# A change to a kernel

A Trainium2 kernel in Tile for eight cores. Each change is traced through the code before it is run; then its result is given, and at the end why.

## The inputs

From the reference program:

~~~python
kernel_name = 'mk_prb_d1_jaxref_r2_8f5806'
_drawn_inputs = setup_float32
def setup_float32(seed: int=0):
    np.random.seed(seed)
    _w = jnp.asarray
    def _L0_attn_setup():
        import jax, jax.numpy as jnp
        import numpy as np
        D_MODEL = 512
        N_HEADS = 64
        D_HEAD = D_MODEL // N_HEADS
        B = 2
        S = 1024
        def _xavier(key, fan):
            lim = np.sqrt(6.0 / (2 * fan)).astype(np.float32)
            return jax.random.uniform(key, (fan, fan), dtype=jnp.float32, minval=-lim, maxval=lim)
        key = jax.random.key(0)
        ks = jax.random.split(key, 9)
        blim = 1.0 / np.sqrt(D_MODEL)
        def bias(k):
            return jax.random.uniform(k, (D_MODEL,), dtype=jnp.float32, minval=-blim, maxval=blim)
        return {'x': jax.random.normal(ks[0], (B, S, D_MODEL), dtype=jnp.float32), 'Wq': _xavier(ks[1], D_MODEL), 'bq': bias(ks[2]), 'Wk': _xavier(ks[3], D_MODEL), 'bk': bias(ks[4]), 'Wv': _xavier(ks[5], D_MODEL), 'bv': bias(ks[6]), 'Wo': _xavier(ks[7], D_MODEL), 'bo': jnp.zeros((D_MODEL,), dtype=jnp.float32), 'beta': jnp.zeros((1,), dtype=jnp.float32)}
    _L0_attn_in = _L0_attn_setup()
    def _L0_ffn_setup():
        import jax, jax.numpy as jnp
        import numpy as np
        FP8_MAX = 448.0
        key = jax.random.key(0)
        k_x, k_w, k_b = jax.random.split(key, 3)
        B, S, IN, OUT = (4, 4096, 512, 512)
        x = jax.random.normal(k_x, (B, S, IN), dtype=jnp.float32)
        w_fp32 = jax.random.normal(k_w, (OUT, IN), dtype=jnp.float32)
        weight_fp8 = w_fp32.astype(jnp.float8_e4m3fn).astype(jnp.float32)
        bias = jax.random.normal(k_b, (OUT,), dtype=jnp.float32)
        input_scale = jnp.ones((1,), dtype=jnp.float32)
        weight_scale = jnp.ones((1,), dtype=jnp.float32)
        return {'x': x, 'weight_fp8': weight_fp8, 'bias': bias, 'input_scale': input_scale, 'weight_scale': weight_scale}
    _L0_ffn_in = _L0_ffn_setup()
    _d = {'L0_attn_x': _L0_attn_in['x'], 'L0_attn_Wq': _L0_attn_in['Wq'], 'L0_attn_bq': _L0_attn_in['bq'], 'L0_attn_Wk': _L0_attn_in['Wk'], 'L0_attn_bk': _L0_attn_in['bk'], 'L0_attn_Wv': _L0_attn_in['Wv'], 'L0_attn_bv': _L0_attn_in['bv'], 'L0_attn_Wo': _L0_attn_in['Wo'], 'L0_attn_bo': _L0_attn_in['bo'], 'L0_attn_beta': _L0_attn_in['beta'], 'L0_ffn_weight_fp8': _L0_ffn_in['weight_fp8'], 'L0_ffn_bias': _L0_ffn_in['bias'], 'L0_ffn_input_scale': _L0_ffn_in['input_scale'], 'L0_ffn_weight_scale': _L0_ffn_in['weight_scale']}
    _x0 = _d['L0_attn_x']
    _d['L0_attn_x'] = jax.random.normal(jax.random.fold_in(jax.random.key(0), 1), (4, 2048, 512), dtype=_x0.dtype)
    del _x0
    return _d
def setup_float32(seed=0):
    import zlib
    import numpy as np
    out = dict(_drawn_inputs(seed))
    spreads = {'L0_attn_bo': (0.0, 0.8)}
    factors = {'L0_attn_Wq': 8.0,
     'L0_attn_bq': 24.819,
     'L0_attn_Wk': 8.0,
     'L0_attn_bk': 27.858,
     'L0_attn_Wv': 8.0,
     'L0_attn_bv': 8.0,
     'L0_attn_Wo': 8.0}
    for name, (base, spread) in spreads.items():
        noise = np.random.default_rng([zlib.crc32(name.encode()), seed]).standard_normal(out[name].shape)
        drawn = base * np.exp(spread * noise) if base else spread * noise
        out[name] = jnp.asarray(drawn.astype(out[name].dtype))
    for name, factor in factors.items():
        out[name] = (out[name] * factor).astype(out[name].dtype)
    return out
def setup_inputs():
    return {k: jnp.asarray(v).astype(jnp.bfloat16) for k, v in setup_float32(0).items()}
~~~

## The kernel

This version passes the check below.

~~~python
import ml_dtypes
import numpy as np
import concourse.bass as bass
from concourse import mybir
from concourse.libnrt import (
    PhysicalAddress,
    get_dma_mask_from_physical,
    logical_to_physical_core_id,
)
BF = mybir.dt.bfloat16
F32 = mybir.dt.float32
OP = mybir.AluOpType
AF = mybir.ActivationFunctionType
ET = mybir.EngineType
AX = mybir.AxisListType
U16 = mybir.dt.uint16
def input_shard_spec():
    return {"L0_attn_x": (("core_a", "core_b"), "hbm", None)}
def _consts():
    p = np.arange(128)
    t = np.zeros((128, 748), np.float32)
    head = (p[:, None] // 8) % 4
    t[:, 0:4] = head == np.arange(4)[None]
    t[:, 4:76] = (p[:, None] // 8) % 8 == (np.arange(72) // 9)[None]
    t[:, 76:108] = np.arange(32)[None] >= (p[:, None] % 32)
    t[:, 108:236] = np.eye(128)
    t[:, 236:748] = -1.0 * ((p[:, None] % 64) == (np.arange(512) // 8)[None])
    return t.astype(ml_dtypes.bfloat16)
def _peer(arm, rank):
    core = arm.logical - arm.logical % 8 + rank
    phys = logical_to_physical_core_id(core, arm.node_id_4)
    pa = PhysicalAddress.from_phys(phys, node_id=arm.node_id_4)
    return pa, get_dma_mask_from_physical(arm.pa.phys, pa.phys)
def _mask_between(arm, src, dst):
    base = arm.logical - arm.logical % 8
    s = logical_to_physical_core_id(base + src, arm.node_id_4)
    d = logical_to_physical_core_id(base + dst, arm.node_id_4)
    return get_dma_mask_from_physical(s, d)
def kernel(tc, ins, outs):
    from contextlib import ExitStack
    nc = tc.nc
    x = ins["L0_attn_x"]
    W = {n: ins["L0_attn_W" + n] for n in "qkvo"}
    W["f"] = ins["L0_ffn_weight_fp8"]
    out = outs[0]
    NB = 8
    V, A, G, PE = nc.vector, nc.scalar, nc.gpsimd, nc.tensor
    def bc(ap, shape):
        return ap.broadcast_to(shape)
    es = ExitStack()
    with es:
        P1 = es.enter_context(tc.tile_pool(name="p1", bufs=1))
        Q2 = es.enter_context(tc.tile_pool(name="q2", bufs=2))
        PT = es.enter_context(tc.tile_pool(name="pt", bufs=1, space=bass.MemoryType.PSUM))
        PW = es.enter_context(tc.tile_pool(name="pw", bufs=1, space=bass.MemoryType.PSUM))
        PX = es.enter_context(tc.tile_pool(name="px", bufs=1, space=bass.MemoryType.PSUM))
        PS = es.enter_context(tc.tile_pool(name="ps", bufs=3, space=bass.MemoryType.PSUM))
        PO = es.enter_context(tc.tile_pool(name="po", bufs=1, space=bass.MemoryType.PSUM))
        ph1 = ExitStack()
        R1 = ph1.enter_context(tc.tile_pool(name="r1", bufs=1))
        R2 = ph1.enter_context(tc.tile_pool(name="r2", bufs=2))
        R3 = ph1.enter_context(tc.tile_pool(name="r3", bufs=3))
        es.enter_context(tc.manual_schedule())
        x_sb = P1.tile([128, NB, 512], BF, name="x_sb")
        xr = x.rearrange("o (b p) d -> p (o b) d", p=128)
        WT = {n: P1.tile([128, 4, 512], BF, name="wt_" + n) for n in "kqvfo"}
        def load_x(eng, b, n):
            eng.dma_start(x_sb[:, b : b + n, :], xr[:, b : b + n, :])
        def load_w(n):
            nc.sync.dma_start_transpose(WT[n][:], W[n][:, :])
        load_x(nc.sync, 0, 1)
        load_w("k")
        load_x(A, 1, 1)
        table = nc.inline_tensor(_consts(), name="ctab")
        cst = P1.tile([128, 748], BF, name="cst")
        nc.sync.dma_start(cst[:], table[:])
        load_w("q")
        load_x(nc.sync, 4, 2)
        load_x(nc.sync, 6, 2)
        load_w("v")
        mask4 = P1.tile([128, 4], F32, name="mask4")
        smask = cst[:, 4:76]
        causal = cst[:, 76:108]
        ident = cst[:, 108:236]
        headneg = cst[:, 236:748]
        warm = P1.tile([128, 1], F32, name="warm")
        ones = P1.tile([1, 128], BF, name="ones")
        mhalf = P1.tile([128, 2], F32, name="mhalf")
        zero = P1.tile([128, 512], BF, name="zero")
        V.memset(warm[:], 0.0)
        V.memset(zero[:], 0.0)
        V.memset(ones[:], 1.0)
        V.memset(mhalf[:], -0.5)
        first = P1.tile([1, 128], BF, name="first")
        V.memset(first[:], 0.0)
        V.memset(first[:, 0:1], -1.0)
        A.activation(warm[:], warm[:], AF.Exp)
        load_x(A, 2, 2)
        idle = PW.tile([128, 512], F32, name="w")
        def spin(n):
            for _ in range(n):
                PE.matmul(idle[:], zero[:, 0:128], zero[:], start=True, stop=True)
        rows = R1.tile([1, 3, 512], BF, name="rows")
        for i, n in enumerate("kqv"):
            G.dma_start(rows[:, i, :], ins["L0_attn_b" + n][:].unsqueeze(0))
        scal = P1.tile([128, 4], BF, name="scal")
        for i, n in enumerate(("L0_attn_beta", "L0_ffn_input_scale", "L0_ffn_weight_scale")):
            G.dma_start(scal[:, i : i + 1], ins[n][:].unsqueeze(0).broadcast_to([128, 1]))
        be = P1.tile([128, 1], F32, name="be")
        sw = P1.tile([128, 1], F32, name="sw")
        rin = P1.tile([128, 1], F32, name="rin")
        rbc = R1.tile([128, 2, 512], BF, name="rbc")
        crow = P1.tile([128, 512], F32, name="crow")
        vbd = [P1.tile([128, 2, 4, 4, 144], BF, name=f"vbd{i}") for i in range(2)]
        carry = P1.tile([128, 4, 72], BF, name="carry")
        csend = P1.tile([128, 4, 72], BF, name="csend")
        out_sb = x_sb
        mv = P1.tile([128, NB, 2], F32, name="mv")
        st6 = P1.tile([128, NB, 6], F32, name="st6")
        pk = P1.tile([128, NB, 2], F32, name="pk")
        pky = P1.tile([128, NB, 2], F32, name="pky")
        vep = P1.tile([128, NB], F32, name="vep")
        MAG = float(1.5 * 2 ** 14)
        xnT, xqT, qT, kT, xns, xqs = {}, {}, {}, {}, {}, {}
        def stats(b):
            V.bn_stats(st6[:, b, :], x_sb[:, b, :])
            V.bn_aggr(mv[:, b, :], st6[:, b, :])
        def scales(b):
            bs = slice(b, b + 2)
            V.tensor_scalar(vep[:, bs], mv[:, bs, 1], 1e-5, None, OP.add)
            G.tensor_tensor(pk[:, bs, 0], vep[:, bs], mhalf[:], OP.pow)
        def offsets(b):
            bs = slice(b, b + 2)
            V.scalar_tensor_tensor(pk[:, bs, 1], mv[:, bs, 0], -1.0, pk[:, bs, 0], OP.mult, OP.mult)
        def center(b):
            A.activation(xns[b // 2][:, b % 2, :], x_sb[:, b, :], AF.Identity, bias=pk[:, b, 1:2], scale=pk[:, b, 0:1])
            G.memset(xns[b // 2][:, b % 2, 0:1], 1.0)
        def new_xn(pr):
            xns[pr] = R2.tile([128, 2, 512], BF, name="xn")
            xnT[pr] = R3.tile([128, 2, 4, 128], BF, name="xnT")
        def flip_xn(pr):
            nc.sync.dma_start_transpose(xnT[pr][:].rearrange("p b k t -> p (b k) t"), xns[pr][:].rearrange("p b d -> p (b d)"))
        ys = {}
        def quant(b):
            ys[b] = R2.tile([128, 512], F32, name="y")
            A.activation(ys[b][:], x_sb[:, b, :], AF.Identity, bias=pky[:, b, 1:2], scale=pky[:, b, 0:1])
        def quant2(b):
            pr, j = b // 2, b % 2
            if j == 0:
                xqs[pr] = R2.tile([128, 2, 512], BF, name="xq")
            xq = xqs[pr][:, j, :]
            hi = ys[b][:].bitcast(U16).rearrange("p (n two) -> p n two", two=2)[:, :, 1]
            V.tensor_scalar(xq.bitcast(U16), hi, 8.0, None, OP.add)
            V.tensor_scalar(xq.bitcast(U16), xq.bitcast(U16), 0xFFF0, None, OP.bitwise_and)
            V.tensor_scalar(xq, xq, MAG, MAG, OP.add, OP.subtract)
            V.tensor_scalar(xq, xq, 448.0, -448.0, OP.min, OP.max)
            if j:
                flip_to(xqT, xqs, "xqT", pr, (0, 1))
        wbs, fps = {}, {}
        def fold_row(n):
            fps[n] = PS.tile([128, 512], F32, name="s")
            PE.matmul(fps[n][:], ones[:], WT[n][0:1, 0, :], start=True, stop=True, skip_group_check=True)
            wbs[n] = R2.tile([128, 512], BF, name="wb")
            A.copy(wbs[n][:], fps[n][:])
        def fold_bias(i, n):
            PE.matmul(fps[n][:], first[:], rows[:, i, :], start=False, stop=True, skip_group_check=True)
        def fold_sub(n):
            for k in range(1, 4):
                V.tensor_tensor(WT[n][:, k, :], WT[n][:, k, :], wbs[n][:], OP.subtract)
            V.tensor_tensor(WT[n][:, 0, :], WT[n][:, 0, :], fps[n][:], OP.subtract)
        v_sb = P1.tile([128, NB, 4, 16, 9], BF, name="v_sb")
        sall = P1.tile([128, NB, 4, 4, 72], BF, name="sall")
        acc = PO.tile([128, 2, 512], F32, name="o")
        run = acc[:, 0, 0:288].rearrange("p (g e) -> p g e", e=72)
        acx = PX.tile([128, 512], F32, name="x")
        loc = [a[:, 0:432].rearrange("p (g j e) -> p g j e", g=2, j=3) for a in (acc[:, 1, :], acx[:])]
        kx, qx, kps, qps, ms, mTs, zs = {}, {}, {}, {}, {}, {}, {}
        def proj(n, b):
            ps = PS.tile([128, 512], F32, name="s")
            for k in (1, 2, 3, 0):
                PE.matmul(ps[:], xnT[b // 2][:, b % 2, k, :], WT[n][:, k, :], start=(k == 1), stop=(k == 0), skip_group_check=True)
            return ps
        def peak_k(b):
            ms[b] = R3.tile([128, 128], BF, name="m")
            V.tensor_reduce(ms[b][:, 0:64], kps[b][:].rearrange("p (h d) -> p h d", d=8), AX.X, OP.max)
        def peak_q(b):
            V.tensor_reduce(ms[b][:, 64:128], qps[b][:].rearrange("p (h d) -> p h d", d=8), AX.X, OP.max)
        def turn(b):
            mps = PT.tile([128, 128], BF, name="t")
            PE.transpose(mps[:], ms[b][:], ident)
            mTs[b] = R3.tile([128, 128], BF, name="mT")
            A.copy(mTs[b][:], mps[:])
        def expo(b):
            pr, j = b // 2, b % 2
            if j == 0:
                kx[pr] = R3.tile([128, 2, 512], BF, name="kx")
                qx[pr] = R2.tile([128, 2, 512], BF, name="qx")
            PE.matmul(kps[b][:], mTs[b][0:64, :], headneg[0:64, :], start=False, stop=True, skip_group_check=True)
            PE.matmul(qps[b][:], mTs[b][64:128, :], headneg[64:128, :], start=False, stop=True, skip_group_check=True)
            A.activation(kx[pr][:, j, :], kps[b][:], AF.Exp, scale=be[:])
        def expo_q(b):
            pr, j = b // 2, b % 2
            A.activation(qx[pr][:, j, :], qps[b][:], AF.Exp, scale=be[:])
        def sums(b):
            pr, j = b // 2, b % 2
            k3 = kx[pr][:, j, :].rearrange("p (h d) -> p h d", d=8)
            if b == NB - 1:
                zs[b] = R2.tile([128, 16, 4], F32, name="z1")
                V.tensor_reduce(zs[b][:].rearrange("p a h -> p (a h)"), k3, AX.X, OP.add)
                return
            z4 = R2.tile([128, 64, 4], F32, name="z4")
            z2 = R2.tile([128, 64, 2], F32, name="z2")
            zs[b] = R2.tile([128, 16, 4], F32, name="z1")
            G.tensor_tensor(z4[:], k3[:, :, 0:4], k3[:, :, 4:8], OP.add)
            G.tensor_tensor(z2[:], z4[:, :, 0:2], z4[:, :, 2:4], OP.add)
            G.tensor_tensor(zs[b][:].rearrange("p a h -> p (a h)"), z2[:, :, 0], z2[:, :, 1], OP.add)
        def invert(b):
            with nc.allow_low_precision(reason="one weight per key, in numerator and denominator alike"):
                V.reciprocal(v_sb[:, b, :, :, 8], zs[b][:].rearrange("p a h -> p h a"))
        vps = {}
        def project_v(b, ks):
            if ks[0] == 1:
                vps[b] = PW.tile([128, 64, 8], F32, name="w")
            for k in ks:
                PE.matmul(vps[b][:].rearrange("p (h a) d -> p h a d", h=4), xnT[b // 2][:, b % 2, k, :], WT["v"][:, k, :].rearrange("p (a h d) -> p h a d", h=4, d=8), start=(k == 1), stop=(k == 0))
        def values(b):
            vv = v_sb[:, b, :, :, :].rearrange("p h a e -> p (h a) e")
            V.tensor_tensor(vv[:, :, 0:8], vps[b][:], bc(vv[:, :, 8:9], [128, 64, 8]), OP.mult)
        def states(b):
            pr, jb = b // 2, b % 2
            for j in (3, 0, 1, 2) if b == NB - 1 else range(4):
                n = 32 * j + 32
                for g in range(4):
                    for u in range(2):
                        a = 4 * g + 2 * u
                        rr = slice(64 * u, 64 * u + 64)
                        dst = loc[g // 2][rr, g % 2, j, :] if j < 3 else run[rr, g, :]
                        st = (j == 0 and g % 2 == 0) if j < 3 else (b == 0 and g == 0)
                        PE.matmul(dst.rearrange("p (i h e) -> p i h e", i=2, h=4), kx[pr][0:n, jb, 32 * a : 32 * a + 64], v_sb[0:n, b, :, a : a + 2, :].rearrange("p h i e -> p i h e"), start=st, stop=True, skip_group_check=True)
        def keep(b):
            A.copy(sall[:, b + 1, :, 3, :] if b < NB - 1 else csend[:], run)
            for gp in range(2):
                A.copy(sall[:, b, 2 * gp : 2 * gp + 2, 0:3, :], loc[gp])
        def flip_to(d, s, nm, pr, js):
            if 0 in js:
                d[pr] = P1.tile([128, 2, 4, 128], BF, name=f"{nm}{pr}")
            sl = slice(js[0], js[-1] + 1)
            nc.sync.dma_start_transpose(d[pr][:, sl, :, :].rearrange("p b k t -> p (b k) t"), s[pr][:, sl, :].rearrange("p b d -> p (b d)"))
        def flip(b):
            pr, j = b // 2, b % 2
            if pr < 3 and j == 0:
                return
            js = (j,) if pr == 3 else (0, 1)
            flip_to(kT, kx, "kT", pr, js)
            flip_to(qT, qx, "qT", pr, js)
        PD = es.enter_context(tc.tile_pool(name="pd", bufs=1, space=bass.MemoryType.DRAM))
        vd = [PD.tile([256, 576], BF, name=f"vd{i}") for i in range(4)]
        def drain(pr):
            nc.sync.dma_start(vd[pr][:].rearrange("(b p) f -> p b f", p=128), v_sb[:, 2 * pr : 2 * pr + 2, :, :, :].rearrange("p b h a e -> p b (h a e)"))
        def fill(pr):
            t = vbd[pr % 2]
            for h in range(4):
                nc.sync.dma_start(
                    t[32 * h : 32 * h + 32, :, :, h, :].rearrange("p b j f -> p (b j) f"),
                    vd[pr][:].rearrange("(q s) (h f) -> h s q f", s=32, f=144)[h],
                )
        pts, kbds = {}, {}
        def widen(b):
            pr, pj = b // 2, b % 2
            kbds[b] = Q2.tile([128, 16, 4, 32], BF, name="kbd")
            for h in range(4):
                src = kT[pr][:, pj, :, :].rearrange("p g (j s) -> p (g j) s", s=32)
                if h < 3:
                    V.tensor_scalar(kbds[b][:, :, h, :], src, mask4[:, h : h + 1], None, OP.mult)
                else:
                    A.activation(kbds[b][:, :, h, :], src, AF.Copy, scale=mask4[:, h : h + 1])
        def tidy(b):
            V.tensor_tensor(sall[:, b, :, 3, :], sall[:, b, :, 3, :], carry[:], OP.add)
            f = sall[:, b, :, :, :].rearrange("p g j e -> p (g j) e")
            V.tensor_tensor(f, f, bc(smask.unsqueeze(1), [128, 16, 72]), OP.mult)
        def scores(b):
            pr, pj = b // 2, b % 2
            sc = [PS.tile([128, 16, 32], F32, name="s") if i < 3 else (PX if b else PT).tile([128, 16, 32], F32, name="x" if b else "t") for i in range(4)]
            for g in range(4):
                for j in range(4):
                    for i in range(4):
                        rr = slice(32 * i, 32 * i + 32)
                        PE.matmul(sc[i][:, 4 * g + j, :], kbds[b][rr, 4 * g + j, :, :].rearrange("p h s -> p (h s)"), qT[pr][rr, pj, g, 32 * j : 32 * j + 32], start=True, stop=True)
            pts[b] = [Q2.tile([128, 16, 32], BF, name=f"pt{i}") for i in range(4)]
            return sc
        def pour(b, sc, i):
            A.copy(pts[b][i][:], sc[i][:])
        def gate(b, i):
            (G if i < 2 else V).tensor_tensor(pts[b][i][:], pts[b][i][:], bc(causal.unsqueeze(1), [128, 16, 32]), OP.mult)
        def local(b, ob, first):
            pr, pj = b // 2, b % 2
            for i in range(4):
                for g in range(4):
                    a = 4 * g + i
                    for j in range(4):
                        PE.matmul(ob[32 * j : 32 * j + 32, i // 2, 72 * g + 36 * (i % 2) : 72 * g + 36 * (i % 2) + 36].rearrange("p (h e) -> p h e", e=9), pts[b][i][:, 4 * g + j, :], vbd[pr % 2][:, pj, j, :, 9 * a : 9 * a + 9], start=(first and g == 0 and i % 2 == 0), stop=True, skip_group_check=True)
        def past(b, ob, first):
            pr, pj = b // 2, b % 2
            for g in range(4):
                for u in range(2):
                    rr = slice(64 * u, 64 * u + 64)
                    PE.matmul(ob[:, u, 72 * g : 72 * g + 72], qT[pr][rr, pj, g, :], sall[rr, b, g, 3, :], start=(first and g == 0), stop=True, skip_group_check=True)
            for g in range(4):
                for j in range(1, 4):
                    for u in range(2):
                        rr = slice(64 * u, 64 * u + 64)
                        cs = slice(32 * j, 32 * j + 32)
                        PE.matmul(ob[cs, u, 72 * g : 72 * g + 72], qT[pr][rr, pj, g, cs], sall[rr, b, g, j - 1, :], start=False, stop=True, skip_group_check=True, tile_position=(64 * u, 32 * j))
        def normalize(b, ob):
            o_sb = Q2.tile([128, 4, 128], BF, name="o_sb")
            rd = Q2.tile([128, 2, 32], F32, name="rd")
            of = ob[:, :, 0:288].rearrange("p u (q e) -> p u q e", e=9)
            V.reciprocal(rd[:], of[:, :, :, 8])
            on = o_sb[:].rearrange("p g (i f) -> p g i f", i=4)
            for u in range(2):
                V.tensor_tensor(
                    on[:, :, 2 * u : 2 * u + 2, :].rearrange("p g i (h d) -> p g (i h) d", d=8),
                    ob[:, u, 0:288].rearrange("p (g q e) -> p g q e", g=4, e=9)[:, :, :, 0:8],
                    bc(rd[:, u, :].rearrange("p (g q) -> p g q", g=4).unsqueeze(3), [128, 4, 8, 8]), OP.mult)
            return o_sb
        def ffn(b):
            pr, pj = b // 2, b % 2
            fo = PW.tile([128, 512], F32, name="w")
            for k in range(4):
                PE.matmul(fo[:], xqT[pr][:, pj, k, :], WT["f"][:, k, :], start=(k == 0), stop=False)
            return fo
        def turn_o(b, o_sb):
            tps = PT.tile([128, 4, 128], BF, name="t")
            for g in range(4):
                PE.transpose(tps[:, g, :], o_sb[:, g, :], ident)
            oT = Q2.tile([128, 4, 128], BF, name="oT")
            A.copy(oT[:], tps[:])
            return oT
        def finish(b, fo, oT):
            for k in range(4):
                PE.matmul(fo[:], oT[:, k, :], WT["o"][:, k, :], start=False, stop=(k == 3))
            V.tensor_tensor(out_sb[:, b, :], fo[:], xc[:, b, :], OP.add)
        spin(12)
        stats(0)
        stats(1)
        scales(0)
        G.memset(vbd[0][:].bitcast(F32), 0.0)
        G.memset(vbd[1][:].bitcast(F32), 0.0)
        new_xn(0)
        fold_row("k")
        for b in range(2):
            V.tensor_scalar(xns[0][:, b, :], x_sb[:, b, :], mv[:, b, 0:1], pk[:, b, 0:1], OP.subtract, OP.mult)
            V.memset(xns[0][:, b, 0:1], 1.0)
            tp = PS.tile([128, 4, 128], BF, name="s")
            for k in range(4):
                PE.transpose(tp[:, k, :], xns[0][:, b, 128 * k : 128 * k + 128], ident)
            A.copy(xnT[0][:, b, :, :], tp[:])
        fold_bias(0, "k")
        spin(3)
        fold_sub("k")
        A.activation(be[:], scal[:, 0:1], AF.Exp)
        for t in range(NB + 2):
            on = t < NB
            if t in (1, 2):
                c = 2 * t + 2
                stats(c)
                stats(c + 1)
                scales(c)
            if on:
                kps[t] = proj("k", t)
                peak_k(t)
                if t == 0:
                    fold_row("q")
                    fold_bias(1, "q")
                    fold_sub("q")
                    stats(2)
                    stats(3)
                    scales(2)
                qps[t] = proj("q", t)
            if t == 8:
                widen(0)
            if 0 <= t - 1 < NB:
                invert(t - 1)
            if on:
                peak_q(t)
            if t == 0:
                fold_row("v")
            if 0 <= t - 2 < NB:
                states(t - 2)
            if 0 <= t - 1 < NB:
                project_v(t - 1, (1, 2))
            if on:
                turn(t)
            if 0 <= t - 1 < NB:
                project_v(t - 1, (3, 0))
            if t == 0:
                fold_bias(2, "v")
            if on:
                expo(t)
                expo_q(t)
                sums(t)
            if 0 <= t - 2 < NB:
                keep(t - 2)
            if 0 <= t - 1 < NB:
                values(t - 1)
            if t == 8:
                widen(1)
                sc = scores(0)
            for b in {2: (0,), 3: (1,), 4: (2, 3), 5: (4, 5), 6: (6, 7)}.get(t, ()):
                quant2(b)
            if t == 0:
                fold_sub("v")
                offsets(0)
                offsets(2)
                V.tensor_tensor(sw[:], scal[:, 1:2], scal[:, 2:3], OP.mult)
                V.reciprocal(rin[:], scal[:, 1:2])
                V.tensor_scalar(pky[:, 0:4, :], pk[:, 0:4, :], rin[:], None, OP.mult)
                V.tensor_copy(mask4[:], cst[:, 0:4])
                G.memset(carry[:], 0.0)
                G.memset(sall[:, 0, :, 3, :], 0.0)
            if t in (1, 2):
                c = 2 * t + 2
                offsets(c)
                V.tensor_scalar(pky[:, c : c + 2, :], pk[:, c : c + 2, :], rin[:], None, OP.mult)
            if t < 3:
                new_xn(t + 1)
                center(2 * t + 2)
                center(2 * t + 3)
                flip_xn(t + 1)
            if t == 0:
                load_w("f")
                load_w("o")
            if t == 2:
                for i, n in enumerate(("L0_attn_bo", "L0_ffn_bias")):
                    G.dma_start(rbc[:, i, :], ins[n][:].unsqueeze(0).broadcast_to([128, 512]))
            if t == 3:
                V.tensor_scalar(WT["f"][:], WT["f"][:], sw[:], None, OP.mult)
                G.tensor_tensor(crow[:], rbc[:, 0, :], rbc[:, 1, :], OP.add)
            for b in {1: (0,), 2: (1,), 3: (2, 3), 4: (4, 5), 5: (6, 7)}.get(t, ()):
                quant(b)
            if on:
                flip(t)
            if t >= 2 and t % 2 == 0:
                drain(t // 2 - 1)
            if t == 4:
                fill(0)
            if t == 5:
                fill(1)
            if t == 8:
                for i in range(2):
                    pour(0, sc, i)
        xc = x_sb
        ph1.close()
        PR = es.enter_context(tc.tile_pool(name="pr", bufs=1, reuse_waits="tile"))
        recv = PR.tile([128, 7, NB, 512], BF, name="recv")
        outf = out.rearrange("n (h b p) d -> n h p b d", p=128, b=NB)
        def ship(b):
            for arm in tc.SwitchCoreId([ET.Pool, ET.SP], n=128):
                r = arm.logical % 8
                if r:
                    pa, m = _peer(arm, 0)
                    cc.remote_dma(recv[:, r - 1, b, :], out_sb[:, b, :], remote_sem=cc.sems[1 + b], pid=pa.pnc, routing_id=pa.rid, dma_engine_mask=m)
                else:
                    n = sum(bin(_mask_between(arm, s, 0)).count("1") for s in range(1, 8))
                    nc.sync.dma_start(outf[0, 0, :, b, :], out_sb[:, b, :])
                    cc.wait_inc(cc.sems[1 + b], n, acquire=[recv[:, :, b, :]])
                    for s in range(1, 8):
                        nc.sync.dma_start(outf[s // 2, s % 2, :, b, :], recv[:, s - 1, b, :])
        pour(0, sc, 2)
        pour(0, sc, 3)
        for i in range(4):
            gate(0, i)
        fo = ffn(0)
        cc = es.enter_context(tc.collective(replica_groups=[list(range(8))], shared_outs=[carry[:], recv[:]], sems=9))
        for arm in tc.SwitchCoreId([ET.Pool], n=128):
            r = arm.logical % 8
            if r % 2 == 0:
                pa, m = _peer(arm, r + 1)
                cc.remote_dma(carry[:], csend[:], remote_sem=cc.sems[0], pid=pa.pnc, routing_id=pa.rid, dma_engine_mask=m)
            else:
                cc.wait_inc(cc.sems[0], bin(_mask_between(arm, r - 1, r)).count("1"), acquire=[carry[:]])
        for b in range(NB + 1):
            on, more = b < NB, b + 1 < NB
            if b:
                oT = turn_o(b - 1, o_sb)
                if on:
                    pour(b, sc, 2)
                    pour(b, sc, 3)
                if more:
                    widen(b + 1)
                    tidy(b + 1)
                if on:
                    gate(b, 2)
                    gate(b, 3)
            if on:
                ob = PO.tile([128, 2, 512], F32, name="o")
            if b:
                if on:
                    past(b, ob, True)
                finish(b - 1, fo, oT)
            if on:
                local(b, ob, b == 0)
                if b == 0:
                    sc = scores(1)
                    tidy(0)
                    past(b, ob, False)
                    tidy(1)
                G.tensor_tensor(x_sb[:, b, :], x_sb[:, b, :], crow[:], OP.add)
            if b in (1, 3):
                fill(2 + b // 2)
            if b:
                ship(b - 1)
            if more and b:
                sc = scores(b + 1)
            if on:
                o_sb = normalize(b, ob)
                if b:
                    fo = ffn(b)
            if more:
                for i in range(2):
                    pour(b + 1, sc, i)
                    gate(b + 1, i)
~~~

## The check

Each version is built for the chip and then run in the instruction-level simulator with its race detector on. The run must end, and the outputs must be finite and agree with the reference within bounds. A version can fail by a data race, a semaphore race, a deadlock, NaN or inf, wrong values, a read of memory that it has not written, or a refusal by the build. The simulator fills memory that was never written with NaN and refuses most reads of bytes that still belong to an earlier tile. Tile gives a tile its slot at its first write; tiles of one tag take their slots in the order in which the code first writes them, while other ready work may be reordered; a deadlock over slots is found when the kernel is built.

## Change 1, to the kernel above

~~~diff
--- before.py
+++ after.py
@@ -56,6 +56,8 @@
         PX = es.enter_context(tc.tile_pool(name="px", bufs=1, space=bass.MemoryType.PSUM))
         PS = es.enter_context(tc.tile_pool(name="ps", bufs=3, space=bass.MemoryType.PSUM))
         PO = es.enter_context(tc.tile_pool(name="po", bufs=1, space=bass.MemoryType.PSUM))
+        K2 = es.enter_context(tc.tile_pool(name="k2", bufs=2))
+        K3 = es.enter_context(tc.tile_pool(name="k3", bufs=3))
         ph1 = ExitStack()
         R1 = ph1.enter_context(tc.tile_pool(name="r1", bufs=1))
         R2 = ph1.enter_context(tc.tile_pool(name="r2", bufs=2))
@@ -142,20 +144,27 @@
             nc.sync.dma_start_transpose(xnT[pr][:].rearrange("p b k t -> p (b k) t"), xns[pr][:].rearrange("p b d -> p (b d)"))
         ys = {}
         def quant(b):
-            ys[b] = R2.tile([128, 512], F32, name="y")
-            A.activation(ys[b][:], x_sb[:, b, :], AF.Identity, bias=pky[:, b, 1:2], scale=pky[:, b, 0:1])
-        def quant2(b):
-            pr, j = b // 2, b % 2
-            if j == 0:
+            if b % 2 == 0:
+                ys[b // 2] = R2.tile([128, 2, 512], F32, name="y")
+            A.activation(ys[b // 2][:, b % 2, :], x_sb[:, b, :], AF.Identity, bias=pky[:, b, 1:2], scale=pky[:, b, 0:1])
+        def quant_steps():
+            for pr in range(4):
                 xqs[pr] = R2.tile([128, 2, 512], BF, name="xq")
-            xq = xqs[pr][:, j, :]
-            hi = ys[b][:].bitcast(U16).rearrange("p (n two) -> p n two", two=2)[:, :, 1]
-            V.tensor_scalar(xq.bitcast(U16), hi, 8.0, None, OP.add)
-            V.tensor_scalar(xq.bitcast(U16), xq.bitcast(U16), 0xFFF0, None, OP.bitwise_and)
-            V.tensor_scalar(xq, xq, MAG, MAG, OP.add, OP.subtract)
-            V.tensor_scalar(xq, xq, 448.0, -448.0, OP.min, OP.max)
-            if j:
+                xq = xqs[pr][:].rearrange("p b d -> p (b d)")
+                hi = ys[pr][:].rearrange("p b d -> p (b d)").bitcast(U16).rearrange("p (n two) -> p n two", two=2)[:, :, 1]
+                V.tensor_scalar(xq.bitcast(U16), hi, 8.0, None, OP.add)
+                yield
+                V.tensor_scalar(xq.bitcast(U16), xq.bitcast(U16), 0xFFF0, None, OP.bitwise_and)
+                yield
+                V.tensor_scalar(xq, xq, MAG, MAG, OP.add, OP.subtract)
+                yield
+                V.tensor_scalar(xq, xq, 448.0, -448.0, OP.min, OP.max)
                 flip_to(xqT, xqs, "xqT", pr, (0, 1))
+                yield
+        steps = quant_steps()
+        def requant(n):
+            for _ in range(n):
+                next(steps)
         wbs, fps = {}, {}
         def fold_row(n):
             fps[n] = PS.tile([128, 512], F32, name="s")
@@ -181,20 +190,20 @@
                 PE.matmul(ps[:], xnT[b // 2][:, b % 2, k, :], WT[n][:, k, :], start=(k == 1), stop=(k == 0), skip_group_check=True)
             return ps
         def peak_k(b):
-            ms[b] = R3.tile([128, 128], BF, name="m")
+            ms[b] = K3.tile([128, 128], BF, name="m")
             V.tensor_reduce(ms[b][:, 0:64], kps[b][:].rearrange("p (h d) -> p h d", d=8), AX.X, OP.max)
         def peak_q(b):
             V.tensor_reduce(ms[b][:, 64:128], qps[b][:].rearrange("p (h d) -> p h d", d=8), AX.X, OP.max)
         def turn(b):
             mps = PT.tile([128, 128], BF, name="t")
             PE.transpose(mps[:], ms[b][:], ident)
-            mTs[b] = R3.tile([128, 128], BF, name="mT")
+            mTs[b] = K3.tile([128, 128], BF, name="mT")
             A.copy(mTs[b][:], mps[:])
         def expo(b):
             pr, j = b // 2, b % 2
             if j == 0:
-                kx[pr] = R3.tile([128, 2, 512], BF, name="kx")
-                qx[pr] = R2.tile([128, 2, 512], BF, name="qx")
+                kx[pr] = K3.tile([128, 2, 512], BF, name="kx")
+                qx[pr] = K2.tile([128, 2, 512], BF, name="qx")
             PE.matmul(kps[b][:], mTs[b][0:64, :], headneg[0:64, :], start=False, stop=True, skip_group_check=True)
             PE.matmul(qps[b][:], mTs[b][64:128, :], headneg[64:128, :], start=False, stop=True, skip_group_check=True)
             A.activation(kx[pr][:, j, :], kps[b][:], AF.Exp, scale=be[:])
@@ -205,12 +214,12 @@
             pr, j = b // 2, b % 2
             k3 = kx[pr][:, j, :].rearrange("p (h d) -> p h d", d=8)
             if b == NB - 1:
-                zs[b] = R2.tile([128, 16, 4], F32, name="z1")
+                zs[b] = K2.tile([128, 16, 4], F32, name="z1")
                 V.tensor_reduce(zs[b][:].rearrange("p a h -> p (a h)"), k3, AX.X, OP.add)
                 return
-            z4 = R2.tile([128, 64, 4], F32, name="z4")
-            z2 = R2.tile([128, 64, 2], F32, name="z2")
-            zs[b] = R2.tile([128, 16, 4], F32, name="z1")
+            z4 = K2.tile([128, 64, 4], F32, name="z4")
+            z2 = K2.tile([128, 64, 2], F32, name="z2")
+            zs[b] = K2.tile([128, 16, 4], F32, name="z1")
             G.tensor_tensor(z4[:], k3[:, :, 0:4], k3[:, :, 4:8], OP.add)
             G.tensor_tensor(z2[:], z4[:, :, 0:2], z4[:, :, 2:4], OP.add)
             G.tensor_tensor(zs[b][:].rearrange("p a h -> p (a h)"), z2[:, :, 0], z2[:, :, 1], OP.add)
@@ -237,8 +246,9 @@
                         dst = loc[g // 2][rr, g % 2, j, :] if j < 3 else run[rr, g, :]
                         st = (j == 0 and g % 2 == 0) if j < 3 else (b == 0 and g == 0)
                         PE.matmul(dst.rearrange("p (i h e) -> p i h e", i=2, h=4), kx[pr][0:n, jb, 32 * a : 32 * a + 64], v_sb[0:n, b, :, a : a + 2, :].rearrange("p h i e -> p i h e"), start=st, stop=True, skip_group_check=True)
+        def keep_run(b):
+            A.copy(sall[:, b + 1, :, 3, :] if b < NB - 1 else csend[:], run)
         def keep(b):
-            A.copy(sall[:, b + 1, :, 3, :] if b < NB - 1 else csend[:], run)
             for gp in range(2):
                 A.copy(sall[:, b, 2 * gp : 2 * gp + 2, 0:3, :], loc[gp])
         def flip_to(d, s, nm, pr, js):
@@ -359,55 +369,47 @@
         spin(3)
         fold_sub("k")
         A.activation(be[:], scal[:, 0:1], AF.Exp)
-        for t in range(NB + 2):
-            on = t < NB
+        slots = {3: (2, 2), 4: (1, 2), 5: (1, 2), 6: (1, 2), 7: (2, 1)}
+        for t in range(NB):
             if t in (1, 2):
                 c = 2 * t + 2
                 stats(c)
                 stats(c + 1)
                 scales(c)
-            if on:
-                kps[t] = proj("k", t)
-                peak_k(t)
-                if t == 0:
-                    fold_row("q")
-                    fold_bias(1, "q")
-                    fold_sub("q")
-                    stats(2)
-                    stats(3)
-                    scales(2)
-                qps[t] = proj("q", t)
-            if t == 8:
-                widen(0)
-            if 0 <= t - 1 < NB:
+            kps[t] = proj("k", t)
+            peak_k(t)
+            if t == 0:
+                fold_row("q")
+                fold_bias(1, "q")
+                fold_sub("q")
+                stats(2)
+                stats(3)
+                scales(2)
+            qps[t] = proj("q", t)
+            peak_q(t)
+            if t:
                 invert(t - 1)
-            if on:
-                peak_q(t)
+            requant(slots.get(t, (0, 0))[0])
             if t == 0:
                 fold_row("v")
-            if 0 <= t - 2 < NB:
+            if t >= 2:
                 states(t - 2)
-            if 0 <= t - 1 < NB:
-                project_v(t - 1, (1, 2))
-            if on:
-                turn(t)
-            if 0 <= t - 1 < NB:
-                project_v(t - 1, (3, 0))
-            if t == 0:
+            if t:
+                project_v(t - 1, (1,))
+            turn(t)
+            if t:
+                project_v(t - 1, (2, 3, 0))
+            else:
                 fold_bias(2, "v")
-            if on:
-                expo(t)
-                expo_q(t)
-                sums(t)
-            if 0 <= t - 2 < NB:
+            expo(t)
+            expo_q(t)
+            if t:
+                values(t - 1)
+            sums(t)
+            if t >= 2:
+                keep_run(t - 2)
                 keep(t - 2)
-            if 0 <= t - 1 < NB:
-                values(t - 1)
-            if t == 8:
-                widen(1)
-                sc = scores(0)
-            for b in {2: (0,), 3: (1,), 4: (2, 3), 5: (4, 5), 6: (6, 7)}.get(t, ()):
-                quant2(b)
+            requant(slots.get(t, (0, 0))[1])
             if t == 0:
                 fold_sub("v")
                 offsets(0)
@@ -438,17 +440,31 @@
                 G.tensor_tensor(crow[:], rbc[:, 0, :], rbc[:, 1, :], OP.add)
             for b in {1: (0,), 2: (1,), 3: (2, 3), 4: (4, 5), 5: (6, 7)}.get(t, ()):
                 quant(b)
-            if on:
-                flip(t)
+            if t == 6:
+                widen(0)
+            flip(t)
             if t >= 2 and t % 2 == 0:
                 drain(t // 2 - 1)
             if t == 4:
                 fill(0)
             if t == 5:
                 fill(1)
-            if t == 8:
-                for i in range(2):
-                    pour(0, sc, i)
+        invert(7)
+        project_v(7, (1, 2, 3, 0))
+        states(6)
+        keep_run(6)
+        keep(6)
+        values(7)
+        drain(3)
+        states(7)
+        widen(1)
+        keep_run(7)
+        sc = scores(0)
+        for i in range(4):
+            pour(0, sc, i)
+            V.tensor_tensor(pts[0][i][:], pts[0][i][:], bc(causal.unsqueeze(1), [128, 16, 32]), OP.mult)
+        keep(7)
+        fo = ffn(0)
         xc = x_sb
         ph1.close()
         PR = es.enter_context(tc.tile_pool(name="pr", bufs=1, reuse_waits="tile"))
@@ -466,11 +482,6 @@
                     cc.wait_inc(cc.sems[1 + b], n, acquire=[recv[:, :, b, :]])
                     for s in range(1, 8):
                         nc.sync.dma_start(outf[s // 2, s % 2, :, b, :], recv[:, s - 1, b, :])
-        pour(0, sc, 2)
-        pour(0, sc, 3)
-        for i in range(4):
-            gate(0, i)
-        fo = ffn(0)
         cc = es.enter_context(tc.collective(replica_groups=[list(range(8))], shared_outs=[carry[:], recv[:]], sems=9))
         for arm in tc.SwitchCoreId([ET.Pool], n=128):
             r = arm.logical % 8
~~~

### Trace

1. The diff, hunk by hunk.
- Pools: K2 (2 bufs) and K3 (3 bufs) are opened in SBUF before `ph1`.
- Quantization: `y` becomes one [128, 2, 512] F32 tile per pair. `quant2` becomes the generator `quant_steps`, drawn by `requant(n)`.
- Tags `m`, `mT`, `kx` move from R3 to K3; `qx`, `z4`, `z2`, `z1` move from R2 to K2.
- `keep` is split; `keep_run` copies `run`.
- The loop shrinks from 10 trips to 8, with a new engine order and a `slots` table. `widen(0)` moves to t=6.
- A straight-line tail replaces trips 8 and 9, and holds all pours and gates of block 0 and `ffn(0)`.
- The old pours, gates and `ffn(0)` below `ship` are removed.

2. Does the generator run out or run ahead? Each pair yields four times, so 16 in all. `slots` sums to 4+3+3+3+3 = 16.
- t=3: pair 0, steps 1–4.
- t=4: pair 1, steps 1–3.
- t=5: pair 1 step 4, then pair 2 steps 1–2.
- t=6: pair 2 steps 3–4 and pair 3 step 1.
- t=7: pair 3 steps 2, 3 and 4.

The sixteenth `next` ends on the last `yield`, so no StopIteration is raised. `flip_to` is defined below `steps = quant_steps()`, but the body starts only at t=3, when that name is bound.

3. Is every `ys` written before step 1 reads it? `quant` writes blocks 0 and 1 at t=1 and 2, 2–3 at the end of t=3, 4–5 at the end of t=4, and 6–7 at the end of t=5. Step 1 reads come at t=3, 4, 5 (second call) and 6. Both halves are present each time.

4. Slots of `y` (2): ys[2], first written at t=4, takes the slot of ys[0], last read at t=3. ys[3] at t=5 takes that of ys[1], read at t=4. For `xq` (2), xqs[2] begins at t=5, after the flip of xqs[0] was issued at t=3. xqs[3] begins at t=6, after pair 1's flip at t=5. Each reuse waits for readers that stand earlier in the code.

5. Shapes: `ys[pr]` flattened is [128, 1024] F32, as U16 [128, 2048], and `[:, :, 1]` gives 1024 elements, matching `xq`. The operations and constants are the former ones over twice the length, and act per element. All operands lie in SBUF on the Vector engine.

6. Space per partition, with K2 and K3 now living through the second phase.
- P1 comes to about 106,208: x_sb 8192, WT 20480, vbd 18432, sall 18432, kT and qT 16384, v_sb 9216, xqT 8192, and small tiles.
- Q2 is 10,496 × 2 = 20,992.
- K2 is 3840 × 2 = 7680; K3 is 2560 × 3 = 7680.

This common part is 142,560. Phase one adds R1 5120, R2 9216 × 2 = 18,432 and R3 6144, giving 172,256. Phase two adds `recv`, 7·8·512·2 = 57,344, giving 199,904. The Trainium skill puts usable SBUF at about 208 KiB, or 212,992, which leaves some 13,000 bytes. PSUM is unchanged: 1+1+1+3+2 = 8 banks.

7. Moved ring tags: kx[3] at t=6 reuses kx[0], whose last readers are `states(1)` at t=3 and the flip at t=1. qx[2] at t=4 reuses qx[0], flipped at t=1. `m` and `mT` keep three buffers. `new_xn(3)` at t=2 stands after `project_v(1, ...)`, so xnT[0]'s readers precede it.

8. Order within a middle trip, t=4. PE: proj k, proj q, `states(2)`, project_v(3) k=1, transpose, project_v(3) k=2,3,0, then the two max-subtraction matmuls. The transpose lands in bank `t` between accumulations in bank `w`, so could it clear partial sums? Its zero region is its own bank; the value sums are untouched.

Vector: peak_k, peak_q, `invert(3)`, steps, `values(3)`, steps. `values(3)` needs PE work that depends on the transpose only by queue order, and the transpose needs `peak_q(4)`, which is earlier. `sums(4)` now follows `values(3)`; `zs[3]` was made in trip 3, and `invert(3)` precedes `values(3)`. No cycle forms.

9. Trip 7: `values(6)` precedes the Vector `sums(7)`, which waits for ACT's exponential. The PE work behind that needs `turn(7)` only, and `peak_q(7)` is already issued. `invert(7)` in the tail has its `zs[7]`.

10. Split `keep`: `run` accumulates over blocks, so each snapshot must fall between states(b) and states(b+1). In the loop, `keep_run(t - 2)` follows `states(t - 2)` in one trip. In the tail the order is `states(6)`, `keep_run(6)`, `keep(6)`, `states(7)`, `keep_run(7)`. So sall[7] holds blocks 0–6 and `csend` holds 0–7. `keep(6)` reads `loc` before `states(7)` overwrites it. `keep(7)` is late, but nothing writes `acc` or `acx` in between: `scores(0)` uses three `s` banks and, with b=0, bank `t`.

11. Bank hand-over in the tail. `vps[7]` needs `w` after `values(6)`; `ffn(0)` needs it after `values(7)`, issued earlier. The `s` slots are freed by `expo(7)` and `expo_q(7)`. `t` is freed by the mT copy of block 7. The new `ob` needs `o` after `keep(7)`, and `scores(1)` needs `x` after `keep(7)`; both stand later in program order. `turn_o(0)` needs `t` after `pour(0, sc, 3)`, now in the tail. ACT's chain of keep_run(7), pours, keep(7) waits on PE `states(7)` and `scores(0)`, neither of which needs `keep(7)`. No slot cycle.

12. Early `widen(0)` at t=6 reads kT[0], flipped at t=1, and `mask4`, copied at t=0. `widen(1)` takes the second `kbd` slot. `widen(2)` at b=1 waits for `scores(0)`, long issued.

13. Dropped trips: `drain(3)`, formerly at t=8, appears after `values(7)`; fills 0 and 1 stay in the loop, fills 2 and 3 in the second loop. Are block 0's removed pours all replaced? The tail pours and gates i=0..3. The gating is now all on the Vector engine, with SBUF operands and the same broadcast. At b=0 the second loop pours nothing for block 0, so nothing is doubled.

14. Collectives: the semaphore lines are unaltered. `recv` now overlays R1–R3 and formerly free space; the last users there (project_v(7), pair 3's flip) are issued before `ph1.close()`. How the ready signal covers those tiles is not printed, but `recv` is declared in `shared_outs` as before, with tile-wise reuse waits.

15. The transposing DMAs, including those inside the generator, are all on `nc.sync`, so there is one transpose stream. The last one waits on Vector step 16, which needs nothing from a later SP instruction.

16. Weighing: no fault turned up in counts, slots, space or order. The riskiest new access is the late `keep(7)` reading `loc` beside `scores(0)`; `(PX if b else PT)` closes it by keeping block 0 off bank `x`. The forecast is a pass, with leftover doubt on unprinted allocator and collective details.

Verdict before the run: it passes the check (chance of passing: 88 in 100).

### Result

The version passed the check.

## Why change 1 passed

A near version read memory that it had not written, or went out of bounds:

~~~text
concourse.bass_interp.WorkerFailure: Worker process crashed during simulation: 1 (exit code 1), 2 (exit code 1), 3 (exit code 1), 4 (exit code 1), 5 (exit code 1), 6 (exit code 1), 7 (exit code 1), 8 (exit code 1)
Worker 1 raised RuntimeError: Attempt to read data for sbuf tensor y_703 (id: 96) accessed memory that's potentially conflicting with
- y_538 (line 148, id: 77)
(The other workers' errors are in this exception's `raised`, and on stderr.)
~~~

From that version to this one:

~~~diff
--- before.py
+++ after.py
@@ -439,5 +439,5 @@
                 V.tensor_scalar(WT["f"][:], WT["f"][:], sw[:], None, OP.mult)
                 G.tensor_tensor(crow[:], rbc[:, 0, :], rbc[:, 1, :], OP.add)
-            for b in {1: (0,), 2: (1,), 3: (2, 3), 4: (4, 5), 5: (6,), 6: (7,)}.get(t, ()):
+            for b in {1: (0,), 2: (1,), 3: (2, 3), 4: (4, 5), 5: (6, 7)}.get(t, ()):
                 quant(b)
             if t == 6:
~~~

The place that could most easily break is the merged `y` tile. One [128, 2, 512] tile now serves a pair, and the tag in R2 has two slots, so `ys[3]` reuses the slot of `ys[1]`. Step 1 of `quant_steps` reads the whole pair at once through `hi`, so both halves must have been written before that call.

The generator draws 4 steps at t=3, 3 at t=4, 3 at t=5, and 1 then 2 in the two calls of t=6. The thirteenth draw, step 1 of pair 3, therefore falls in the second `requant` of t=6, which stands above the `quant` loop of that trip. The entry `5: (6, 7)` writes both halves of `ys[3]` at the end of t=5.

In the near version, `5: (6,), 6: (7,)` puts `quant(7)` after that read. Half 1 of the tile then had no write yet, and its bytes still belonged to the slot's earlier tile. The message says this: a read of `y_703` conflicts with `y_538`. Only pair 3 is read before its tile is fully written, and its slot was that of pair 1, so these are `ys[3]` and `ys[1]`. The deciding rule, given with the check and shown by the message, is that most reads of bytes still owned by an earlier tile are refused, this Vector read among them. Tile orders only accesses as the code writes them, so a later write cannot serve an earlier read.

The trace in hindsight. The forecast was right. Step 3, backed by the draw table in step 2, decided it: it puts blocks 6–7 at t=5 and pair 3's read at t=6, exactly the margin that the near version lost. Step 4 has the slot pair right, `ys[3]` over `ys[1]`. The recount gives 142,560, 172,256 and 199,904 bytes, and 16 draws, as written. One sentence of step 15 is false as it stands: the flip that waits on the sixteenth draw is the last of the generator's flips, not the last transposing DMA, because `flip(7)` issues the flips of `kT[3]` and `qT[3]` later in trip 7, and these wait on the exponentials of block 7. All are on `nc.sync` in code order, so the conclusion of that step holds. Step 16 named `keep(7)` as the riskiest access, while the near run shows that the `quant` table was the tighter one; step 3 had closed it. Step 14 rested on unprinted collective and allocator lines; the simulator pass settles that doubt for the simulator only; no run on a chip is shown.

To carry over. When per-block tiles are merged into a pair tile and the consumer becomes a stepped generator, count the draws to find the trip and position of each pair's first read, and check that every part of the tile is written above it in the code.
